# A change to a kernel

A Trainium2 kernel in raw Bass. Each change is traced through the code before it is run; then its result is given, and at the end why.

## The inputs

The reference program's inputs, by name, type and shape:

~~~text
x: float32 [6250, 256]
src: int32 [100000]
dst: int32 [100000]
edge_attr_64: float32 [100000, 64]
edge_weight: float32 [100000]
L0_gnn_weight: float32 [256, 256]
L0_gnn_attn_l: float32 [4, 64]
L0_gnn_attn_r: float32 [4, 64]
L1_gnn_W: float32 [256, 256]
L2_gnn_Wq: float32 [256, 256]
L2_gnn_bq: float32 [256]
L2_gnn_Wk: float32 [256, 256]
L2_gnn_bk: float32 [256]
L2_gnn_Wv: float32 [256, 256]
L2_gnn_bv: float32 [256]
L2_gnn_We: float32 [64, 32]
L2_gnn_be: float32 [32]
L2_gnn_Wo: float32 [256, 256]
L2_gnn_bo: float32 [256]
L2_gnn_ln1_g: float32 [256]
L2_gnn_ln1_b: float32 [256]
L2_gnn_ln2_g: float32 [256]
L2_gnn_ln2_b: float32 [256]
L2_gnn_W1: float32 [256, 1024]
L2_gnn_b1: float32 [1024]
L2_gnn_W2: float32 [1024, 256]
L2_gnn_b2: float32 [256]
L2_gnn_alpha: float32 [1]
L2_gnn_beta: float32 [1]
L3_gnn_W: float32 [256, 256]
L3_gnn_W_e: float32 [64, 256]
L3_gnn_att_src: float32 [8, 32]
L3_gnn_att_dst: float32 [8, 32]
L3_gnn_att_edge: float32 [8, 32]
L3_gnn_bias: float32 [256]
L3_gnn_gamma: float32 [256]
L3_gnn_beta: float32 [256]
~~~

## The kernel

This version passes the check below. Parts that the changes do not touch are left out, as marked.

~~~python
from contextlib import ExitStack
import numpy as np
import concourse.bass as bass
from concourse import mybir
P = 128
N, E, D, ED = 6250, 100000, 256, 64
NT = -(-N // P)
NPAD = NT * P
LAST_ROWS = N - (NT - 1) * P
ET = -(-E // P)
TAIL = E - (ET - 1) * P
UNROLL = 16
NS = -(-(ET + NT - 1) // UNROLL) * UNROLL
SB = -(-NS // P)
H, C = 8, D // 8
H0, C0 = 4, D // 4
C1 = C + 1
AW = H * C1
CH = P // H
CB = NS // CH
# ... lines 21 to 26 stand in the diff
FF = 4 * D
FT = FF // P
EW = 32 + H
EPS = 1e-5
BIG = 1e30
NOWHERE = 1 << 20
F32 = mybir.dt.float32
BF16 = mybir.dt.bfloat16
I32 = mybir.dt.int32
ALU = mybir.AluOpType
ACT = mybir.ActivationFunctionType
AX = mybir.AxisListType
ds = bass.ds
class Kept:
    pass
def wait(eng, sem, value):
    if not isinstance(value, int) or value > 0:
        eng.wait_ge(sem, value)
def ticks(eng, total, unroll, lag, body, peel=1):
    groups = total // unroll
    for it in range(peel):
        for u in range(unroll):
            body(it, u)
    with eng.Fori(peel, groups) as it:
        for u in range(unroll):
            body(it, u)
    for u in range(total - groups * unroll + lag):
        body(groups, u)
def live(it, c, unroll, total):
    return not isinstance(it, int) or 0 <= it * unroll + c < total
def fills(it, c, unroll, ring):
    return it * (unroll // ring) + c // ring + 1
class Chain:
    def __init__(self, eng, sem):
        self.eng, self.sem, self.n = eng, sem, 0
    def __call__(self, ins):
        self.n += 1
        ins.then_inc(self.sem, 1)
        self.eng.wait_ge(self.sem, self.n)
def walk_tables(nc, k, src, dst, ew):
    with ExitStack() as c:
        sb = lambda name, shape, dt=F32: c.enter_context(nc.sbuf_tensor(name, shape, dt))
        sem = lambda name: c.enter_context(nc.semaphore(name))
        pad_row = sb("pad_row", [2, 4 * P], I32)
        same_i = sb("same_i", [P, NS], I32)
        pad_key = sb("pad_key", [1, P])
        last_dst = sb("last_dst", [1, ET], I32)
        last_shr = sb("last_shr", [1, ET], I32)
        last_f = sb("last_f", [1, 2, ET])
        tile_i = sb("tile_i", [1, ET], I32)
        step_i = sb("step_i", [P, SB], I32)
        step_col = sb("step_col", [P, SB])
        node_i = sb("node_i", [P, NT], I32)
        node_col = sb("node_col", [P, NT])
        less = sb("less", [P, ET])
        i_col = sb("i_col", [P, SB])
        j_col = sb("j_col", [P, SB])
        base_col = sb("base_col", [P, SB])
        jbase = sb("jbase", [P, SB])
        i_idx = sb("i_idx", [P, SB], I32)
        ij_row = sb("ij_row", [SB, 2, P], I32)
        before = sb("before", [P, NT])
        before_idx = sb("before_idx", [P, NT], I32)
        lo = sb("lo", [P, NT])
        lo_row = sb("lo_row", [NT, P])
        lo_next = sb("lo_next", [NT, P])
        deg_row = sb("deg_row", [NT, P])
        end_row = sb("end_row", [1, P])
        rows = sb("rows", [P, 2, 4 * P], I32)
        nrows = sb("nrows", [P, 4, 4 * P], I32)
        ncmp = sb("ncmp", [P, P])
        rowf = sb("rowf", [P, 2, 5, P])
        d1 = sb("d1", [P, P])
        ge0 = sb("ge0", [P, P])
        valid = sb("valid", [P, P])
        pv = c.enter_context(nc.psum_tensor("pv", [P, 2, 2, 512], F32))
        pt = [c.enter_context(nc.psum_tensor(f"ptab{n}", [P, 4, P], F32)) for n in range(2)]
        s_pad, s_tail, s_last, s_tab, s_io = sem("pad"), sem("tail"), sem("last"), sem("tab"), sem("io")
        s_key0 = sem("padkey")
        s_ij, s_ijrow, s_ijback = sem("ij"), sem("ijrow"), sem("ijback")
# ... lines 107 to 115 left out
        with nc.Block() as block:
# ... lines 117 to 160 left out
            def _(pool):
# ... lines 162 to 167 left out
                nc.gpsimd.iota(tile_i[:, :], [[1, ET]], base=0, channel_multiplier=0).then_inc(s_io, 1)
                nc.gpsimd.iota(step_i[:, :], [[P, SB]], base=0, channel_multiplier=1).then_inc(s_io, 1)
                nc.gpsimd.iota(node_i[:, :], [[P, NT]], base=0, channel_multiplier=1).then_inc(s_io, 1)
                nc.gpsimd.iota(k.iota_i[:, :], [[1, P]], base=0, channel_multiplier=0).then_inc(s_io, 1)
                nc.gpsimd.memset(k.ident[:, :], 0.0).then_inc(s_io, 1)
                nc.gpsimd.memset(k.ones[:, :], 1.0).then_inc(s_io, 1)
                pool.wait_ge(s_io, 6)
                nc.gpsimd.affine_select(out=k.ident[:, :], in_=k.ident[:, :], compare_op=ALU.not_equal, fill=1.0,
# ... lines 176 to 190 left out
            def _(pe):
# ... lines 192 to 199 left out
                nc.tensor.transpose(pt[0][0:SB, 0, :], base_col[:, :], k.ident[:, :])
                nc.tensor.transpose(pt[0][0:SB, 1, :], j_col[:, :], k.ident[:, :]).then_inc(s_bcast, 1)
                pe.wait_ge(s_ijrow, 1)
                for b in range(SB):
# ... lines 204 to 206 left out
                    for n in range(4):
                        last = nc.tensor.transpose(pt[b % 2][:, n, :], rowf[:, b % 2, n, :], k.ident[:, :])
# ... lines 209 to 211 left out
                nc.tensor.transpose(pt[0][0:NT, 0, :], lo[:, :], k.ident[:, :]).then_inc(s_lot, 1)
                pe.wait_ge(s_degr, 1)
                nc.tensor.transpose(pt[1][:, 0, 0:NT], deg_row[:, :], k.ident[0:NT, 0:NT]).then_inc(s_degt, 1)
# ... lines 215 to 231 left out
            def _(dve):
                v = Chain(dve, s_vec)
                dve.wait_ge(s_io, 4)
                v(nc.vector.tensor_copy(k.iota[:, :], k.iota_i[:, :]))
# ... lines 236 to 314 left out
def globals_of(nc, c):
# ... lines 316 to 325 left out
    k.ident = sb("ident", [P, P])
    k.iota = sb("iota", [P, P])
# ... lines 328 to 386 left out
def project(nc, tag, k, x, func, outs):
# ... lines 388 to 390 left out
    with ExitStack() as c:
# ... lines 392 to 401 left out
        with nc.Block() as block:
# ... lines 403 to 433 left out
            def _(pe):
                def body(it, u):
                    t = it * U + u
                    if live(it, u, U, NT):
                        pe.wait_ge(s_z, t + 1)
                        wait(pe, s_zt, t - 1)
                        for n in range(KT):
                            last = nc.tensor.transpose(pt[u % 2][:, n * P:(n + 1) * P], z[:, u % 2, n * P:(n + 1) * P],
                                                       k.ident[:, :])
# ... lines 443 to 471 left out
def aggregate(nc, tag, k, table, weights):
    R, W, LAG = 8, 4, 2
    width = AW if weights else D
    with ExitStack() as c:
# ... lines 476 to 487 left out
        with nc.Block() as block:
# ... lines 489 to 504 left out
            def _(dve):
# ... lines 506 to 509 left out
                def body(it, u):
                    t = it * UNROLL + u
                    if live(it, u, UNROLL, NS):
                        wait(dve, s_mm, t - W + 1)
                        last = nc.vector.tensor_scalar(sel[:, u % W, :], k.iota[:, :], k.drel[:, ds(t, 1)], None,
# ... lines 515 to 563 left out
def layer0_edges(nc, k, xr, src, dst, t0, al0):
    TG = 7
    W0 = D + H0
    with ExitStack() as c:
# ... lines 568 to 580 left out
        with nc.Block() as block:
# ... lines 582 to 586 left out
            def _(pe):
                pe.wait_ge(s_f, 1)
                nc.tensor.transpose(pt[:, 0, 0:NT], erf[:, 0, :], k.ident[0:NT, 0:NT])
                nc.tensor.transpose(pt[:, 1, 0:NT], erf[:, 1, :], k.ident[0:NT, 0:NT]).then_inc(s_t, 1)
# ... lines 591 to 647 left out
def layer2_scores(nc, k, keys, queries, we, ef):
    R, W, EB = 8, 4, 4
    with ExitStack() as c:
# ... lines 651 to 661 left out
        pq = [c.enter_context(nc.psum_tensor(f"sc_q{n}", [P, 512], F32)) for n in range(W)]
# ... lines 663 to 667 left out
        with nc.Block() as block:
# ... lines 669 to 699 left out
            def _(dve):
                heads = lambda a: a.rearrange("p (h c) -> p h c", h=H)
                def body(it, u):
                    t = it * UNROLL + u
                    if live(it, u, UNROLL, NS):
                        wait(dve, s_tr, t - W + 1)
                        nc.vector.tensor_scalar(sel[:, u % W, :], k.iota[:, :], k.drel[:, ds(t, 1)], None,
# ... lines 707 to 717 left out
                    if live(it, b, UNROLL, NS):
# ... lines 719 to 721 left out
                        nc.vector.tensor_tensor(prod[:, b % W, :], prod[:, b % W, :], pq[b % W][:, 0:D],
# ... lines 723 to 732 left out
            def _(pe):
                j = [None]
                def body(it, u):
                    t = it * UNROLL + u
                    if live(it, u, UNROLL, NS):
# ... lines 738 to 740 left out
                        nc.tensor.transpose(pt[u % 2][:, 0:P], sel[:, u % W, :], k.ident[:, :])
                        nc.tensor.transpose(pt[u % 2][:, P:2 * P], efr[:, u % EB, :], k.ident[:, :]).then_inc(s_tr, 1)
                    r = u - 1
                    if live(it, r, UNROLL, NS):
# ... lines 745 to 753 left out
                        nc.tensor.matmul(pq[r % W][:, 0:D], tr[:, r % 2, 0:P], queries[:, ds(j[0][r % 4] * D, D)],
# ... lines 755 to 762 left out
                    if live(it, u, UNROLL, NS):
                        act.wait_ge(s_tr, t + 1)
                        wait(act, s_q, t - 1)
                        nc.scalar.activation(tr[:, u % 2, :], pt[u % 2][:, 0:2 * P], ACT.Copy).then_inc(s_cp, 1)
                    r = u - 2
                    if live(it, r, UNROLL, NS):
                        s = it * UNROLL + r
                        act.wait_ge(s_q, s + 1)
                        wait(act, s_key, s - W + 1)
                        nc.scalar.activation(k.ae[:, ds(s * H, H)], pw[r % 2][:, C:EW], ACT.Copy)
                        nc.scalar.activation(epr[:, r % W, :], pw[r % 2][:, 0:C], ACT.Copy).then_inc(s_ae, 1)
                ticks(act, NS, UNROLL, 2, body)
                act.wait_ge(s_ae, NS)
    for n in range(R):
        k.seen[n] += 16 * (NS // R)
def run_flags(nc, k):
    R, S = NS // CF, CF
    with ExitStack() as c:
        sb = lambda name, shape, dt=F32: c.enter_context(nc.sbuf_tensor(name, shape, dt))
        keys = [sb(f"rf_k{n}", [R, S, P]) for n in range(3)]
        flags = sb("rf_f", [R, S, RW])
        s_ld, s_v, s_st = (c.enter_context(nc.semaphore(n)) for n in ("rf_ld", "rf_v", "rf_st"))
        with nc.Block() as block:
            @block.vector
            def _(dve):
                v = Chain(dve, s_v)
                v(nc.vector.tensor_reduce(k.smask[:, :], k.ident[:, :].rearrange("p (s h) -> p s h", h=H), AX.X, ALU.add))
                v(nc.vector.tensor_reduce(k.hmask[:, :], k.ident[:, :].rearrange("p (s h) -> p h s", h=H), AX.X, ALU.add))
                v(nc.vector.tensor_copy(k.hmask_t[:, :].rearrange("p (s h) -> p s h", h=H),
                                        k.ident[0:H, 0:H].unsqueeze(1).to_broadcast([H, G, H])))
                dve.wait_ge(s_ld, 48)
                own, later = flags[:, :, 0:P], keys[2][:, :, :]
                v(nc.vector.tensor_tensor(own, keys[1][:, :, :], keys[0][:, :, :], ALU.not_equal))
                v(nc.vector.tensor_tensor(later, keys[2][:, :, :], keys[1][:, :, :], ALU.not_equal))
                v(nc.vector.tensor_scalar(own, own, -BIG, None, ALU.mult))
                v(nc.vector.tensor_scalar(later, later, -BIG, None, ALU.mult))
                v(nc.vector.tensor_copy(flags[:, :, P:P + 1], keys[2][:, :, P - 1:P]))
                v(nc.vector.tensor_reduce(flags[:, :, P + 1], own, AX.X, ALU.min))
                v(nc.vector.tensor_reduce(flags[:, :, P + 2], later, AX.X, ALU.min))
            @block.sync
            def _(sp):
                for n in range(3):
                    sp.dma_start(keys[n][:, :, :], k.keys.ap()[P - 1 + n:P - 1 + n + NS * P]
                                 .rearrange("(r s e) -> r s e", r=R, s=S)).then_inc(s_ld, 16)
                sp.wait_ge(s_v, 10)
                for h in range(H):
                    sp.dma_start(k.runs.ap().rearrange("(r s h) n -> r s h n", s=S, h=H)[:, :, h, :],
                                 flags[:, :, :]).then_inc(s_st, 16)
                sp.wait_ge(s_st, 16 * H)
def layer3_edges(nc, k, table, a_dst):
    U, LAG = 2 * G, 2
    FW = G * H
    half = 8
    with ExitStack() as c:
        sb = lambda name, shape, dt=F32: c.enter_context(nc.sbuf_tensor(name, shape, dt))
        sem = lambda name: c.enter_context(nc.semaphore(name))
        idx = sb("le_idx", [P, U // half, half], I32)
        got = sb("le_got", [P, U, AW])
        sel = sb("le_sel", [P, U, P])
        tr = sb("le_tr", [P, 2, 4 * P], BF16)
        ae = sb("le_ae", [P, 2, FW])
        flags = sb("le_flags", [P, 2, RW + 1])
        lg = sb("le_lg", [P, FW])
        ex = sb("le_ex", [P, 2, FW])
        run = sb("le_run", [P, P])
        mx = sb("le_mx", [P, P])
        cols = sb("le_cols", [P, 3, G])
        heads = sb("le_heads", [H, 3, G])
        chain = sb("le_chain", [H, 2, G + 1])
        chain_b = sb("le_chainb", [H, G])
        ini = sb("le_ini", [P, G])
        init = sb("le_init", [P, 2])
        rise = sb("le_rise", [H, 1])
        drop = sb("le_drop", [H, P])
        drop_row = sb("le_droprow", [1, H])
        fac_row = sb("le_facrow", [1, H])
        fac = sb("le_fac", [P, H])
        wgt = sb("le_wgt", [P, 2, AW])
        cur = sb("le_cur", [P, 4, AW])
        scaled = sb("le_scaled", [P, AW])
        ps = lambda name: c.enter_context(nc.psum_tensor(name, [P, 512], F32))
        pa = [ps(f"le_pa{n}") for n in range(2)]
        pt = [ps(f"le_pt{n}") for n in range(2)]
        pq, pb, px = ps("le_pq"), ps("le_pb"), ps("le_px")
        s_idx, s_turn, s_got = sem("le_sidx"), sem("le_turn"), k.got[0:2]
        s_sel, s_tr, s_cp, s_q = sem("le_ssel"), sem("le_str"), sem("le_scp"), sem("le_sq")
        s_stat, s_pe, s_ex, s_f = sem("le_stat"), sem("le_spe"), sem("le_sex"), sem("le_sf")
        s_rhs, s_mm, s_cur, s_acc, s_init = sem("le_rhs"), sem("le_mm"), sem("le_scur"), sem("le_acc"), sem("le_sinit")
        s_scaled = sem("le_sscaled")
        s_ld = [sem(f"le_ld{n}") for n in range(2)]
        STATS = ["add_src", "add_edge", "ones", "leaky", "mask", "scan", "tail", "cols", "heads", "carry", "chain",
                 "ini", "init", "rescan", "back", "cols_b", "heads_b", "chain_b", "ini_b", "init_b", "reback", "rise",
                 "drop", "subtract", "fac_row", "fac"]
        MOVES = ["logits", "tails", "starts", "firsts", "ends", "maxima", "drop", "factor"]
        stat = lambda b, name: b * len(STATS) + STATS.index(name) + 1
        move = lambda b, name: b * len(MOVES) + MOVES.index(name) + 1
        per_step = lambda a: a.rearrange("p (s h) -> p s h", h=H)
        rev = lambda a: a[:, ::-1]
        def group(it, u, tick, back):
            b, n = it * 2 + u // G - back, u // G - back
            if u % G != tick or not (not isinstance(it, int) or 0 <= b < NG):
                return None
            return b, n % 2, it + n // 2
        with nc.Block() as block:
            @block.sync
            def _(sp):
                def body(it, u):
                    if g := group(it, u, 0, 0):
                        b, par, pair = g
                        wait(sp, s_stat, stat(b - 2, "reback"))
                        sp.dma_start(ae[:, par, :], k.ae_dram.ap()[:, ds(b * FW, FW)]).then_inc(s_ld[par], 16)
                        sp.dma_start(flags[:, par, 0:RW], k.runs.ap()[ds(b * FW, FW), :]).then_inc(s_ld[par], 16)
                ticks(sp, NS, U, 0, body, 2)
                for n in range(2):
                    sp.wait_ge(s_ld[n], 32 * (NG // 2))
            @block.gpsimd
            def _(pool):
                def body(it, u):
                    t = it * U + u
                    if u % half == 0:
                        h = u // half
                        if u % G == 0:
                            wait(pool, s_stat, stat(it * 2 + u // G - 2, "add_src"))
                        nc.gpsimd.tensor_copy(idx[:, h, :], k.src[:, ds(t, half)]).then_inc(s_idx, 1)
                        pool.wait_ge(s_idx, it * (U // half) + h + 1)
                    wait(pool, s_rhs, t - U + 1)
                    pool.sem_inc(s_turn, 1)
                    pool.indirect_dma_start(got[:, u, :], None, table,
                                            bass.IndirectOffsetOnAxis(idx[:, u // half, u % half:u % half + 1], 0)
                                            ).then_inc(s_got[u // G], 16)
                ticks(pool, NS, U, 0, body, 2)
            @block.vector
            def _(dve):
                for n in range(4):
                    nc.vector.memset(cur[:, n, :], 0.0)
                nc.vector.memset(chain_b[:, :], -BIG)
                nc.vector.memset(chain[:, :, :], -BIG).then_inc(s_init, 1)
                dve.wait_ge(s_init, 1)
                def factors(it, u):
                    if g := group(it, u, 0, 2):
                        b, par, pair = g
                        dve.wait_ge(s_f, b + 1)
                        nc.vector.tensor_scalar(fac_row[:, :], drop_row[:, :], 1.0, None, ALU.subtract).then_inc(s_stat, 1)
                    if g := group(it, u, 1, 2):
                        b, par, pair = g
                        dve.wait_ge(s_pe, move(b, "factor"))
                        nc.vector.tensor_scalar(fac[:, :], px[:, 192:192 + H], 1.0, None, ALU.add).then_inc(s_stat, 1)
                def maxima(it, u):
                    if g := group(it, u, 4, 1):
                        b, par, pair = g
                        dve.wait_ge(s_got[par], pair * (16 * G) + (16 * G + k.seen[par]))
                        dve.wait_ge(s_q, b * 4 + 4)
                        wait(dve, s_ex, b)
                        last_cols = got[:, par * G:(par + 1) * G, :].rearrange("p s (h c) -> p s h c", h=H)[:, :, :, C]
                        nc.vector.tensor_tensor(per_step(lg[:, :]), last_cols, per_step(pq[:, 0:FW]),
                                                ALU.add).then_inc(s_stat, 1)
                        dve.wait_ge(s_ld[par], pair * 32 + 32)
                        dve.wait_ge(s_stat, stat(b, "add_src"))
                        nc.vector.tensor_tensor(lg[:, :], lg[:, :], ae[:, par, :], ALU.add).then_inc(s_stat, 1)
                        nc.vector.memset(last_cols, 1.0).then_inc(s_stat, 1)
                    if g := group(it, u, 5, 1):
                        b, par, pair = g
                        dve.wait_ge(s_stat, stat(b, "add_edge"))
                        nc.vector.scalar_tensor_tensor(out=lg[:, :], in0=lg[:, :], scalar=0.2, in1=lg[:, :],
                                                       op0=ALU.mult, op1=ALU.max).then_inc(s_stat, 1)
                        dve.wait_ge(s_stat, stat(b, "leaky"))
                        nc.vector.tensor_tensor(per_step(lg[:, :]), per_step(lg[:, :]),
                                                k.neg[:, ds(b * G, G)].unsqueeze(2).to_broadcast([P, G, H]),
                                                ALU.add).then_inc(s_stat, 1)
                    if g := group(it, u, 6, 1):
                        b, par, pair = g
                        dve.wait_ge(s_pe, move(b, "logits"))
                        nc.vector.tensor_tensor_scan(run[:, :], flags[:, par, 0:P], pb[:, 0:P], -BIG, ALU.add,
# ... lines 936 to 944 left out
                    if g := group(it, u, 8, 1):
                        b, par, pair = g
                        dve.wait_ge(s_pe, move(b, "tails"))
                        nc.vector.tensor_copy(heads[:, :, :], px[0:H, 0:3 * G].rearrange("p (a s) -> p a s", a=3)
# ... lines 949 to 953 left out
                    if g := group(it, u, 9, 1):
                        b, par, pair = g
                        dve.wait_ge(s_pe, move(b, "starts"))
                        nc.vector.tensor_tensor(ini[:, :], px[:, 64:64 + G], k.smask[:, :], ALU.mult).then_inc(s_stat, 1)
                        dve.wait_ge(s_stat, stat(b, "ini"))
                        nc.vector.tensor_reduce(init[:, 0:1], ini[:, :], AX.X, ALU.add).then_inc(s_stat, 1)
                    if g := group(it, u, 10, 1):
                        b, par, pair = g
                        dve.wait_ge(s_stat, stat(b, "init"))
                        nc.vector.tensor_tensor_scan(run[:, :], flags[:, par, 0:P], pb[:, 0:P], init[:, 0:1], ALU.add,
                                                     ALU.max).then_inc(s_stat, 1)
                        dve.wait_ge(s_stat, stat(b, "rescan"))
                        nc.vector.tensor_tensor_scan(rev(mx[:, :]), rev(flags[:, par, 1:P + 1]), rev(run[:, :]), -BIG,
                                                     ALU.add, ALU.max).then_inc(s_stat, 1)
                    if g := group(it, u, 11, 1):
                        b, par, pair = g
                        dve.wait_ge(s_stat, stat(b, "back"))
                        nc.vector.tensor_scalar(cols[:, 0, :], k.smask[:, :], mx[:, 0:1], None,
                                                ALU.mult).then_inc(s_stat, 1)
                    if g := group(it, u, 12, 1):
                        b, par, pair = g
                        dve.wait_ge(s_pe, move(b, "firsts"))
                        nc.vector.tensor_copy(heads[:, 0, :], px[0:H, 96:96 + G]).then_inc(s_stat, 1)
                        dve.wait_ge(s_stat, stat(b, "heads_b"))
                        nc.vector.tensor_tensor_scan(rev(chain_b[:, 0:G - 1]), rev(heads[:, 1, 1:G]),
                                                     rev(heads[:, 0, 1:G]), -BIG, ALU.add, ALU.max).then_inc(s_stat, 1)
                    if g := group(it, u, 13, 1):
                        b, par, pair = g
                        dve.wait_ge(s_pe, move(b, "ends"))
                        nc.vector.tensor_tensor(ini[:, :], px[:, 128:128 + G], k.smask[:, :], ALU.mult).then_inc(s_stat, 1)
                        dve.wait_ge(s_stat, stat(b, "ini_b"))
                        nc.vector.tensor_reduce(init[:, 1:2], ini[:, :], AX.X, ALU.add).then_inc(s_stat, 1)
                    if g := group(it, u, 14, 1):
                        b, par, pair = g
                        dve.wait_ge(s_stat, stat(b, "init_b"))
                        nc.vector.tensor_tensor_scan(rev(mx[:, :]), rev(flags[:, par, 1:P + 1]), rev(run[:, :]),
                                                     init[:, 1:2], ALU.add, ALU.max).then_inc(s_stat, 1)
                        dve.wait_ge(s_stat, stat(b, "reback"))
                        nc.vector.tensor_tensor(rise[:, :], chain[:, par, 0:1], mx[0:H, 0:1],
                                                ALU.subtract).then_inc(s_stat, 1)
                        dve.wait_ge(s_stat, stat(b, "rise"))
                        nc.vector.tensor_scalar_min(drop[:, :], rise[:, 0:1].to_broadcast([H, P]), 0.0).then_inc(s_stat, 1)
                    if g := group(it, u, 15, 1):
                        b, par, pair = g
                        dve.wait_ge(s_pe, move(b, "maxima"))
                        nc.vector.tensor_tensor(lg[:, :], lg[:, :], pb[:, 0:FW], ALU.subtract).then_inc(s_stat, 1)
                def body(it, u):
                    a = u - U
                    factors(it, u)
                    if live(it, a, U, NS):
                        t = it * U + a
                        if u % G == 0:
                            dve.wait_ge(s_ex, it * 2 + u // G - 1)
                        wait(dve, s_mm, t - 1)
                        nc.vector.tensor_tensor(
                            wgt[:, u % 2, :].rearrange("p (h c) -> p h c", h=H),
                            got[:, u, :].rearrange("p (h c) -> p h c", h=H),
                            ex[:, u // G, (u % G) * H:(u % G + 1) * H].unsqueeze(2).to_broadcast([P, H, C1]),
                            ALU.mult).then_inc(s_rhs, 1)
                    r = a - LAG
                    if live(it, r, U, NS):
                        s = it * U + r
                        before = cur[:, (r - 1) % 4, :]
                        wait(dve, s_cur, s)
                        if r % G == 0:
                            dve.wait_ge(s_stat, stat(it * 2 + r // G, "fac"))
                            nc.vector.tensor_tensor(
                                scaled[:, :].rearrange("p (h c) -> p h c", h=H),
                                before.rearrange("p (h c) -> p h c", h=H),
                                fac[:, :].unsqueeze(2).to_broadcast([P, H, C1]), ALU.mult).then_inc(s_scaled, 1)
                            dve.wait_ge(s_scaled, it * 2 + r // G + 1)
                            before = scaled[:, :]
                        dve.wait_ge(s_mm, s + 1)
                        wait(dve, s_acc, s - 3)
                        nc.vector.scalar_tensor_tensor(out=cur[:, r % 4, :], in0=before, scalar=k.same[:, ds(s, 1)],
                                                       in1=pa[r % 2][:, 0:AW], op0=ALU.mult,
                                                       op1=ALU.add).then_inc(s_cur, 1)
                    n = u - 1
                    if live(it, n, U, NS):
                        s = it * U + n
                        wait(dve, s_mm, s - U + 1)
                        nc.vector.tensor_scalar(sel[:, n % U, :], k.iota[:, :], k.drel[:, ds(s, 1)], None,
                                                ALU.is_equal).then_inc(s_sel, 1)
                    maxima(it, u)
                ticks(dve, NS, U, U + LAG, body, 2)
            @block.tensor
# ... lines 1040 to 1045 stand in the diff
                        wait(pe, s_cur, t - 1)
                        nc.tensor.matmul(pa[u % 2][:, 0:AW], sel[:, u, :], wgt[:, u % 2, :], start=True,
                                         stop=True).then_inc(s_mm, 1)
                    n = u - 1
                    if live(it, n, U, NS):
                        pe.wait_ge(s_sel, it * U + n + 1)
                        if n % 4 == 0:
                            wait(pe, s_cp, it * 8 + n // 4 - 1)
                        nc.tensor.transpose(pt[(n // 4) % 2][:, (n % 4) * P:(n % 4 + 1) * P], sel[:, n % U, :],
                                            k.ident[:, :]).then_inc(s_tr, 1)
                    q = u - 5
                    if q % 4 == 0 and live(it, q, U, NS):
                        s, f = it * U + q, it * 8 + q // 4
                        _, j = nc.values_load_multi_w_load_instructions(
                            k.step_j[0:1, ds(s, 4)], engines=(mybir.EngineType.PE,), min_val=0, max_val=NT - 1,
                            skip_runtime_bounds_check_because="j(s) is clamped to the last node tile")
                        pe.wait_ge(s_cp, f + 1)
                        if q % G == 0:
                            wait(pe, s_stat, stat(it * 2 + q // G - 1, "add_src"))
                        for m in range(4):
                            o = (q + m) % G * H
                            for n in range(3):
                                last = nc.tensor.matmul(pq[:, o:o + H], tr[:, (q // 4) % 2, m * P:(m + 1) * P],
                                                        a_dst[:, ds(j[m] * H + n * (NT * H), H)], start=(n == 0),
                                                        stop=(n == 2))
                        last.then_inc(s_q, 1)
                    if g := group(it, u, 5, 1):
                        pe.wait_ge(s_stat, stat(g[0], "mask"))
                        nc.tensor.transpose(pb[:, 0:P], lg[:, :], k.ident[:, :]).then_inc(s_pe, 1)
                    if g := group(it, u, 7, 1):
                        pe.wait_ge(s_stat, stat(g[0], "cols"))
                        nc.tensor.matmul(px[0:H, 0:3 * G], k.hmask[:, :], cols[:, :, :].rearrange("p a s -> p (a s)"),
                                         start=True, stop=True).then_inc(s_pe, 1)
                    if g := group(it, u, 8, 1):
                        pe.wait_ge(s_stat, stat(g[0], "chain"))
                        nc.tensor.matmul(px[:, 64:64 + G], k.hmask_t[:, :], chain[:, g[1], 0:G], start=True,
                                         stop=True).then_inc(s_pe, 1)
                    if g := group(it, u, 11, 1):
                        pe.wait_ge(s_stat, stat(g[0], "cols_b"))
                        nc.tensor.matmul(px[0:H, 96:96 + G], k.hmask[:, :], cols[:, 0, :], start=True,
                                         stop=True).then_inc(s_pe, 1)
                    if g := group(it, u, 12, 1):
                        pe.wait_ge(s_stat, stat(g[0], "chain_b"))
                        nc.tensor.matmul(px[:, 128:128 + G], k.hmask_t[:, :], chain_b[:, :], start=True,
                                         stop=True).then_inc(s_pe, 1)
                    if g := group(it, u, 14, 1):
                        pe.wait_ge(s_stat, stat(g[0], "reback"))
                        nc.tensor.transpose(pb[:, 0:P], mx[:, :], k.ident[:, :]).then_inc(s_pe, 1)
                        pe.wait_ge(s_stat, stat(g[0], "drop"))
                        nc.tensor.matmul(px[:, 160:160 + H], drop[:, :], k.ident[0:H, 0:H], start=True,
                                         stop=True).then_inc(s_pe, 1)
                    if g := group(it, u, 0, 2):
                        pe.wait_ge(s_stat, stat(g[0], "fac_row"))
                        nc.tensor.matmul(px[:, 192:192 + H], sel[0:1, g[1] * G, :], fac_row[:, :], start=True,
                                         stop=True).then_inc(s_pe, 1)
                ticks(pe, NS, U, U, body, 2)
            @block.scalar
            def _(act):
                act_j = [None]
                def body(it, u):
                    e = u - 4
                    if e % 4 == 0 and live(it, e, U, NS):
                        f = it * 8 + e // 4
                        act.wait_ge(s_tr, f * 4 + 4)
                        wait(act, s_q, f - 1)
                        nc.scalar.activation(tr[:, (e // 4) % 2, :], pt[(e // 4) % 2][:, :], ACT.Copy).then_inc(s_cp, 1)
                    r = u - U - LAG
                    if live(it, r, U, NS):
                        s = it * U + r
                        if r % 4 == 0 or u == 0:
                            _, act_j[0] = nc.values_load_multi_w_load_instructions(
                                k.step_j[0:1, ds(s - r % 4, 4)], engines=(mybir.EngineType.Activation,), min_val=0,
                                max_val=NT - 1,
                                skip_runtime_bounds_check_because="j(s) is clamped to the last node tile")
                        act.wait_ge(s_cur, s + 1)
                        wait(act, s_acc, s)
                        nc.scalar.activation(k.acc[:, ds(act_j[0][r % 4] * AW, AW)], cur[:, r % 4, :],
                                             ACT.Copy).then_inc(s_acc, 1)
                    if g := group(it, u, 15, 1):
                        b, par, pair = g
                        act.wait_ge(s_pe, move(b, "drop"))
                        wait(act, s_stat, stat(b - 1, "fac_row"))
                        nc.scalar.activation(drop_row[:, :], px[0:1, 160:160 + H], ACT.Exp).then_inc(s_f, 1)
# ... lines 1129 to 1135 left out
def segment_softmax(nc, tag, k, leaky):
    NB4 = CB // 4
    with ExitStack() as c:
# ... lines 1139 to 1160 left out
        with nc.Block() as block:
# ... lines 1162 to 1229 left out
            def _(pe):
                pe.wait_ge(s_per, 1)
                for g in range(NB4):
                    wait(pe, s_seq, g - 3)
                    for n in range(4):
                        b = g * 4 + n
                        last = nc.tensor.transpose(pt[g % 4][:, n * P:(n + 1) * P], per[:, b * P:(b + 1) * P], k.ident[:, :])
                    last.then_inc(s_t, 1)
                pe.wait_ge(s_max, 1)
                for g in range(NB4):
                    wait(pe, s_sub, g - 3)
                    for n in range(4):
                        b = g * 4 + n
                        last = nc.tensor.transpose(pt[g % 4][:, n * P:(n + 1) * P], k.acc[:, b * P:(b + 1) * P], k.ident[:, :])
# ... lines 1244 to 1283 left out
def fold_gain(nc, k, name, w, width, gain, shift, bias, cols):
    with ExitStack() as c:
        sem = lambda n: c.enter_context(nc.semaphore(name + n))
        pb = [c.enter_context(nc.psum_tensor(f"{name}p{n}", [P, 512], F32)) for n in range(2)]
        s_mm, s_v = sem("mm"), sem("v")
        with nc.Block() as block:
            @block.tensor
            def _(pe):
                if cols:
                    for f in range(width // P):
                        for n in range(KT):
                            last = nc.tensor.matmul(pb[0][:, f:f + 1], w[:, n, f * P:(f + 1) * P], shift[:, n:n + 1],
                                                    start=(n == 0), stop=(n == KT - 1))
                else:
                    for n in range(KT):
                        last = nc.tensor.matmul(pb[0][0:1, 0:width], shift[:, n:n + 1], w[:, n, :], start=(n == 0),
# ... lines 1300 to 1302 left out
            def _(dve):
                v = Chain(dve, s_v)
                dve.wait_ge(s_mm, 1)
                if cols:
                    v(nc.vector.tensor_tensor(bias, bias, pb[0][:, 0:width // P], ALU.add))
                else:
                    v(nc.vector.tensor_tensor(bias, bias, pb[0][0:1, 0:width], ALU.add))
                for n in range(KT):
                    v(nc.vector.tensor_scalar(w[:, n, :], w[:, n, :], gain[:, n:n + 1], None, ALU.mult))
def attention_output(nc, k, y, wo, bo, alpha, rd):
    U = 4
    with ExitStack() as c:
# ... lines 1315 to 1321 left out
        with nc.Block() as block:
# ... lines 1323 to 1349 left out
            def _(pe):
                def body(it, u):
                    t = it * U + u
                    if live(it, u, U, NT):
                        pe.wait_ge(s_a, t + 1)
                        wait(pe, s_at, t - 1)
                        for n in range(KT):
                            last = nc.tensor.transpose(pt[u % 2][:, n * P:(n + 1) * P], a[:, u % 2, n * P:(n + 1) * P],
                                                       k.ident[:, :])
# ... lines 1359 to 1369 left out
def feed_forward(nc, k, y, xr, wf1, bf1, wf2, bf2, beta):
    U = 4
    with ExitStack() as c:
# ... lines 1373 to 1382 left out
        with nc.Block() as block:
# ... lines 1384 to 1422 left out
            def _(pe):
                def body(it, u):
                    t = it * U + u
                    if live(it, u, U, NT):
                        pe.wait_ge(s_z, t + 1)
                        wait(pe, s_zt, t - 1)
                        for n in range(KT):
                            last = nc.tensor.transpose(pt[u % 2][:, n * P:(n + 1) * P], z[:, u % 2, n * P:(n + 1) * P],
                                                       k.ident[:, :])
# ... lines 1432 to 1477 left out
def final_output(nc, k, xr, y, gamma, beta, out):
    with ExitStack() as c:
# ... lines 1480 to 1482 left out
        with nc.Block() as block:
# ... lines 1484 to 1509 left out
            def _(sp):
                def body(it, u):
                    t = it * 4 + u
                    sp.wait_ge(s_3, t + 1)
                    if isinstance(t, int) and t == NT - 1:
# ... lines 1515 to 1718 left out
~~~

## The check

Each version is built for the chip and then run in the instruction-level simulator with its race detector on. The run must end, and the outputs must be finite and agree with the reference within bounds. A version can fail by a data race, a semaphore race, a deadlock, NaN or inf, wrong values, a read of memory that it has not written, or a refusal by the build. The simulator fills memory that was never written with NaN and refuses most reads of bytes that still belong to an earlier tile.

## Change 1, to the kernel above

~~~diff
--- before.py
+++ after.py
@@ -21,6 +21,7 @@
 SEQ = CB * P
 G = P // H
 NG = NS // G
+WARM = 40
 CF = 8
 RW = P + 3
 KT = D // P
@@ -1040,6 +1041,9 @@
             def _(pe):
                 def body(it, u):
                     a = u - U
+                    if isinstance(it, int) and (it, u) == (1, 0):
+                        for n in range(WARM):
+                            nc.tensor.matmul(px[:, 256:256 + P], k.ident[:, :], k.iota[:, :], start=True, stop=True)
                     if live(it, a, U, NS):
                         t = it * U + a
                         pe.wait_ge(s_rhs, t + 1)
~~~

### Trace

1. Hunk 1 adds the constant `WARM = 40`. Hunk 2 acts in the PE body of `layer3_edges`, at `(it, u) == (1, 0)` with `it` an int: 40 matmuls write `px[:, 256:256 + P]` from `k.ident` and `k.iota`, with `start=True, stop=True`. No semaphore is waited on or incremented.

2. How often does the block run? NT = 49 and ET = 782, so NS = 832. G = 16 and U = 32, giving 26 groups. `ticks(pe, NS, U, U, body, 2)` calls the body with int `it` = 0 and 1, then loops 2..25 with a non-int `it`, then runs the tail with `it` = 26. The block is emitted once, and nothing in the loop changes.

3. Are the operands legal? `k.ident` is [P, P] F32 and `k.iota` is [P, P] F32, both in SBUF. The output is 128 partitions by 128 fp32, columns 256..383 of a 512-column bank, so bytes 1024..1535 of 2048. Stationary and moving sizes are both 128. `k.iota` is written by the `tensor_copy` in `walk_tables`, and `k.ident` is filled by its memset and `affine_select`. `sel` and the transposes of this phase already use both, and nothing printed here writes them.

4. Do the new columns overlap a live value? `px` uses columns 0:48, 64:80, 96:112, 128:144, 160:168 and 192:200. None reaches 256, and nobody reads 256:384. By bytes there is no overlap.

5. Can `start=True` spoil an accumulation? It clears the written-bits of the entire bank but not its data. Every other `px` matmul is a single start-and-stop group, so no open sum is lost. The open sums in `pq` lie in another bank. Values stay intact by this route.

6. Could it hang? The block has no wait and no increment, so the counts of `s_pe`, `s_mm`, `s_q` and `s_tr` are unchanged. No cycle is added.

7. Who else touches the `px` bank at that time? `group(it, u, 14, 1)` at (0, 30) gives b = 0 + 1 - 1 = 0. PE waits for `stat(0, "drop")` and writes `px[:, 160:160 + H]`, raising `s_pe` to `move(0, "drop")` = 7. ACT at (0, 31), where `group(it, u, 15, 1)` also gives b = 0, executes `act.wait_ge(s_pe, move(b, "drop"))`. Its second wait, on `stat(-1, "fac_row")` = -26 + 24 + 1 = -1, is skipped. It then reads `px[0:1, 160:160 + H]` for the Exp and increments `s_f`.

8. What does PE wait for between the drop matmul and the new block? At (0, 31), n = 30: `pe.wait_ge(s_sel, 31)`. Since 30 % 4 = 2, there is no `s_cp` wait. q = 26 and 26 % 4 = 2, so that branch is skipped. No group tick 15 exists on PE. Then (1, 0) begins, and the new block stands before `pe.wait_ge(s_rhs, t + 1)`.

9. Does `s_sel` = 31 imply that ACT has read? DVE issues that `tensor_scalar` in body (0, 31) before `maxima(0, 31)`. Its earlier waits reach "rise", "reback" and earlier moves, but none on `s_f` of group 0. DVE first waits for `s_f` in `factors(1, 0)`: `dve.wait_ge(s_f, b + 1)` with b = 0, which comes later. So the Exp read is not ordered before the block.

10. Was this pair ordered before? The next PE write to `px` was the factor matmul at (1, 0), behind `pe.wait_ge(s_stat, stat(g[0], "fac_row"))`. `fac_row` follows `s_f` >= 1, which follows the Exp. That wait stands near the end of the same body, after the new matmuls, so it does not protect them.

11. Do disjoint columns excuse it? The Trainium skill's page on PSUM says that a TensorE write and a ScalarE read in one bank and quadrant collide even at disjoint columns, with no arbitration. ACT reads partition 0 and the block writes partitions 0..127, so quadrant 0 is shared. ACT is released by the drop matmul, while PE has one 128-column transpose and then 40 matmuls to run. The read naturally falls inside that stream.

12. Is DVE also exposed on `px`? Its last group-0 read before this point is `px[:, 128:128 + G]` for `ini_b`. PE's drop matmul waits for a later stat, so that read is done. The later read at 192 waits for `move(b, "factor")`, behind the block in PE order. DVE closes.

13. Bytes, bits, operands and semaphore counts all hold. What remains is PE writing the `px` bank with no order against ACT's Exp read of group 0. The forecast is a PSUM bank conflict, reported as a data race. The residual doubt is whether the detector tracks whole banks for disjoint columns.

Verdict before the run: it fails with a data race (chance of passing: 14 in 100).

### Result

The version failed with a data race.

~~~text
PsumBankConflict: PSUM bank conflict (core 0): Activation READ(le_px) and the earlier PE WRITE(le_px) both use PSUM bank 6, partitions 0-31, and nothing orders them: the earlier instruction is PE instruction #8080 and engine Activation is only synchronized with PE instructions through #8070.
Prior Instruction I-14408 :  PE Matmult out=[dt.float32@le_px_set+256:[[512, 128], [1, 128]]] in=[dt.float32@iota_set:[[128, 128], [1, 128]], dt.float32@ident_set:[[128, 128], [1, 128]]] start_tensor_calc=True stop_tensor_calc=True tile_size=(128, 128) tile_position=(0, 0) 
Current Instruction I-16813 : ACT Activation wait:S[le_spe]>=7 out=[dt.float32@le_droprow_set:[[8, 1], [1, 8]]] in=[dt.float32@le_px_set+160:[[512, 1], [1, 8]], 0, 1, 0] func=ActivationFunctionType.Exp  update:S[le_sf]++1
~~~

## Trying a fix

Step 9 found it: the Activation instruction waiting `le_spe` >= 7 is the group-0 Exp reading `le_px_set+160`; the prior `le_px_set+256` Matmult (#8080) is a warm matmul. Activation is synchronized only through PE #8070. The block lacks a wait on `s_f` >= 1.

~~~diff
--- before.py
+++ after.py
@@ -1043,4 +1043,5 @@
                     a = u - U
                     if isinstance(it, int) and (it, u) == (1, 0):
+                        pe.wait_ge(s_f, 1)
                         for n in range(WARM):
                             nc.tensor.matmul(px[:, 256:256 + P], k.ident[:, :], k.iota[:, :], start=True, stop=True)
~~~

The Exp raises `s_f` on completion, so all 40 matmuls follow its read. No cycle arises: the Exp needs only the earlier drop matmul, and `s_rhs` >= 1 already sits behind the same `s_f` wait in `factors(1, 0)`. Later `s_f` increments follow the counted one on ACT. The next `px` reads wait for later PE moves. What remains is a chance that left-out lines 1129 to 1135 touch this bank. Chance of passing: 93 in 100.

The patched version passed the check.

The run confirms that one wait on `s_f` before the 40 matmuls removes the reported conflict, and no further fault showed; the patched version was not run on a chip. It cures the fault with no order beyond the needed pair, since `s_rhs` >= 1 already came after that Exp. It gives up the overlap of the warm matmuls with the Exp. No other printed place needs the same repair. The doubt about lines 1129 to 1135 brought no failure.

## Why change 1 failed

The deciding rule comes from the Trainium skill's PSUM page: two engines may not use one bank and quadrant at once, disjoint columns included. Before the change, the `fac_row` wait kept PE's next `px` write behind the Exp; the new matmuls stand ahead of it. On a chip an overlap raises `PSUM_COLLISION` and can give the Exp wrong data; neither version was run on a chip.

The trace in hindsight. The forecast was right. Steps 7 to 11 decided it and hold. Recounting gives 26 stats per group, `stat(-1, "fac_row")` = -1, b = 0 and `groups` = 26 in `ticks` (2 peeled, 24 in the loop), as written. The doubt in step 13, whether the detector tracks whole banks for disjoint columns, is settled by the failing run: it reported disjoint columns as one conflict. Step 4's list of `px` columns could not cover the left-out lines, but the finding does not need them. The patched version leaves the columns as they were and adds only the order, and it passed.

To carry over. When dummy or warm-up matmuls are added to a PSUM tensor already in use, check, for each other engine that reads or writes that bank in a quadrant the new matmuls write, which wait orders its access before or after them. Free columns in the bank do not separate the engines, and a later wait in the same body does not cover the new write.
